# A change to a kernel

A Trainium2 kernel in Tile. Each change is traced through the code before it is run; then its result is given, and at the end why.

## The inputs

From the reference program:

~~~python
kernel_name = 'mk_adj_preln_d4_adj_64_1af81e'
~~~

The reference program's inputs, by name, type and shape:

~~~text
x: float32 [4096, 64]
adj: float32 [4096, 4096]
L0_gnn_r: float32 [1]
L0_gnn_w_att: float32 [128, 1]
L0_gnn_b_att: float32 [1]
L1_gnn_W: float32 [128, 64]
L1_gnn_b: float32 [64]
L2_gnn_W: float32 [2, 128, 64]
L3_gnn_weight: float32 [64, 64]
L3_gnn_bias: float32 [64]
~~~

## The kernel

This version passes the check below. Parts that the changes do not touch are left out, as marked.

~~~python
from contextlib import ExitStack
import concourse.bass as bass
import concourse.tile as tile
from concourse import mybir
from concourse._compat import with_exitstack
F32 = mybir.dt.float32
BF16 = mybir.dt.bfloat16
FP8 = mybir.dt.float8e4
I16 = mybir.dt.int16
I32 = mybir.dt.int32
U32 = mybir.dt.uint32
AF = mybir.ActivationFunctionType
ALU = mybir.AluOpType
AX = mybir.AxisListType
P = 128
N = 4096
D = 64
NCH = N // P
QW = 1024
NQ = N // QW
NB = QW // 512
QCH = QW // P
GC = 2
# ... lines 24 to 33 left out
UNIT = 2.0**7
UNIT_F = 2.0**23
NW = N // 16
NS = 4
LB = 4
NV = 24
NO = 4
# ... lines 41 to 46 stand in the diff
    V, S, G, T = nc.vector, nc.scalar, nc.gpsimd, nc.tensor
    keep = ctx.enter_context(tc.tile_pool(name="keep", bufs=1))
    adjp = ctx.enter_context(tc.tile_pool(name="adjp", bufs=3))
    psum = ctx.enter_context(tc.tile_pool(name="psum", bufs=1, space=bass.MemoryType.PSUM))
    def mm_bank(name):
        return psum.tile([P, 512], F32, tag="mm", bufs=4, name=name)
    def acc_banks(q, name):
        return [psum.tile([P, 512], F32, tag=f"acc{NB * (q % 2) + b}", name=f"{name}{q}_{b}") for b in range(NB)]
    def load_adj(q, g, name):
        t = adjp.tile([P, GC, QW], F32, tag="adj", name=f"{name}_adj{q}_{g}")
# ... lines 57 to 76 left out
    b1_t = keep.tile([P, D], F32, name="b1_t")
    nc.scalar.dma_start(b1_t, b1[None, :].to_broadcast([P, D]))
# ... lines 79 to 83 left out
    V.tensor_scalar(ident, diff, 0.0, None, op0=ALU.is_equal)
# ... lines 85 to 103 left out
    def layernorm_relu(pool, h, name):
# ... lines 105 to 114 left out
        _, inv = root(pool, var, NCH, name)
        V.tensor_mul(cen, cen, over_d(inv))
        V.tensor_scalar_max(h, cen, 0.0)
    def transpose_rows(dst, src, cols, name):
        for m in range(NCH // 4):
            pt = mm_bank(f"{name}_t{m}")
            for k in range(4):
                T.transpose(pt[:cols, k * P : (k + 1) * P], src[:, 4 * m + k, :], ident)
            if m % 2:
                V.tensor_copy(dst[:, m * 512 : (m + 1) * 512], pt[:cols, :])
            else:
                S.copy(dst[:, m * 512 : (m + 1) * 512], pt[:cols, :])
    def adj_product(stat, cols, name, done):
        for q in range(NQ):
            acc = acc_banks(q, name)
            for g in range(NG):
                a = load_adj(q, g, name)
                for c in range(GC):
                    n = g * GC + c
                    for b in range(NB):
                        T.matmul(
                            acc[b][:cols, :], stat[:, n, :cols], a[:, c, b * 512 : (b + 1) * 512],
                            start=(n == 0), stop=(n == NCH - 1),
                        )
            done(q, acc)
    with tc.tile_pool(name="l0", bufs=1) as l0:
# ... lines 141 to 159 left out
        V.tensor_scalar(kap_t, c_t, MIN_NORM, T_SMALL2, op0=ALU.mult, op1=ALU.max)
# ... lines 161 to 163 left out
        with tc.tile_pool(name="l0s", bufs=1) as l0s:
# ... lines 165 to 174 left out
            tn, _ = root(l0s, pn, NCH, "pn")
# ... lines 176 to 183 left out
            S.activation(lb, y1, AF.Ln, scale=-1.0, bias=two_t)
# ... lines 185 to 213 left out
        def work(tag, name, **kw):
            return l0w.tile([P, GC, QW], F32, tag=tag, name=name, **kw)
        def stage1(q, g, st):
            st["w"] = load_adj(q, g, "l0")
            den, gap = work("t1", f"den{q}_{g}"), work("t2", f"gap{q}_{g}")
            pr, y, e = work("t3", f"pr{q}_{g}"), work("t4", f"y{q}_{g}"), work("t5", f"e{q}_{g}")
            st.update(den=den, gap=gap, pr=pr, y=y, e=e)
            for c in range(GC):
                n = g * GC + c
                for b in range(NB):
                    i0 = q * QW + b * 512
                    pd = mm_bank(f"pd{q}_{n}_{b}")
                    T.matmul(pd, lden[:, n * P : (n + 1) * P], rhs[: D + 2, i0 : i0 + 512], start=True, stop=True)
                    pg = mm_bank(f"pg{q}_{n}_{b}")
                    T.matmul(pg, ldis[:, n * P : (n + 1) * P], rhs[: D + 2, i0 : i0 + 512], start=True, stop=True)
                    at = (slice(None), c, slice(b * 512, (b + 1) * 512))
                    V.tensor_scalar_max(den[at], pd, MIN_NORM)
                    V.scalar_tensor_tensor(gap[at], den[at], kap_t, pg, op0=ALU.mult, op1=ALU.max)
                G.tensor_mul(pr[:, c, :], gap[:, c, :], den[:, c, :])
                S.activation(y[:, c, :], pr[:, c, :], AF.Abs_reciprocal_sqrt, bias=floor[:, n : n + 1])
# ... lines 234 to 243 left out
        def stage3(q, g, st, left_bc, acc):
            sig = work("sg", f"sg{q}_{g}", bufs=1)
            for c in range(GC):
                y1, la, lb = (st[k][:, c, :] for k in ("den", "pr", "e"))
                S.activation(la, y1, AF.Ln)
                S.activation(lb, y1, AF.Ln, scale=-1.0, bias=two_t)
            for c in range(GC):
                n = g * GC + c
                S.activation(sig[:, c, :], left_bc, AF.Sigmoid, bias=right[:, n : n + 1])
# ... lines 253 to 266 left out
        def finish(q, acc):
            vt = l0w.tile([D + 1, QW], F32, tag="vt", bufs=1, name=f"vt{q}")
            for b in range(NB):
                S.copy(vt[:, b * 512 : (b + 1) * 512], acc[b][: D + 1, :])
            for m in range(QCH // 4):
                pt = mm_bank(f"vut{q}_{m}").rearrange("p (k d) -> p k d", k=4)
                for k in range(4):
                    col = (4 * m + k) * P
                    T.transpose(pt[:, k, : D + 1], vt[:, col : col + P], ident[: D + 1, : D + 1])
                n = q * QCH + 4 * m
                S.copy(vu[:, n : n + 4, :], pt[:, :, : D + 1])
        steps = [(q, g) for q in range(NQ) for g in range(NG)]
        state, lefts, accs = {}, {}, {}
        with tc.tile_pool(name="l0w", bufs=2) as l0w:
            for k in range(len(steps) + 1):
                if k < len(steps):
                    q, g = steps[k]
                    if g == 0:
                        lefts[q] = l0w.tile([P, QW], F32, tag="left", name=f"left{q}")
                        for b in range(NB):
                            i0 = q * QW + b * 512
                            pb = mm_bank(f"pl{q}_{b}")
                            T.matmul(pb, sel, rhs[:, i0 : i0 + 512], start=True, stop=True)
                            V.tensor_copy(lefts[q][:, b * 512 : (b + 1) * 512], pb)
                    state[k] = {}
                    stage1(q, g, state[k])
                if k > 0:
# ... lines 294 to 296 left out
                    stage3(q, g, state.pop(k - 1), lefts[q], accs[q])
                    if g == NG - 1:
                        finish(q, accs[q])
                if k < len(steps):
                    stage2(*steps[k], state[k])
        with tc.tile_pool(name="l0e", bufs=1) as l0e:
# ... lines 303 to 344 left out
            _, ien = root(l0e, a, NCH, "en")
# ... lines 346 to 350 left out
    lw = ctx.enter_context(tc.tile_pool(name="lw", bufs=2))
# ... lines 352 to 354 left out
    layernorm_relu(ls, ha[:, :, :D], "ln1")
# ... lines 356 to 359 left out
    def l1_done(q, acc):
# ... lines 361 to 363 left out
        for b in range(NB):
            at = slice(b * 512, (b + 1) * 512)
            i0 = q * QW + b * 512
            V.tensor_add(ag[:D, at], acc[b][:D, :], h_t[:, i0 : i0 + 512])
            S.copy(ag[D : D + 1, at], acc[b][D : D + 1, :])
# ... lines 369 to 375 left out
        for m in range(QCH // 4):
            pz = mm_bank(f"pz1_{q}_{m}").rearrange("p (k s e) -> p k s e", k=4, s=2)
# ... lines 378 to 385 left out
        V.tensor_add(z, z, along_d(b1_t, QCH))
# ... lines 387 to 392 left out
        _, inr = root(lw, nr, QCH, f"nr{q}")
# ... lines 394 to 396 left out
    adj_product(ha, D + 1, "l1", l1_done)
    cur = lp.tile([P, NCH, D], F32, tag="h", name="h2")
    layernorm_relu(ls, cur, "ln2")
    for hop in range(2):
# ... lines 401 to 403 left out
        def l2_done(q, acc, hop=hop, cur_t=cur_t, nxt=nxt):
            ag = lw.tile([D + 1, QW], F32, tag="ag", name=f"ag2_{hop}_{q}")
            for b in range(NB):
                V.tensor_copy(ag[:D, b * 512 : (b + 1) * 512], acc[b][:D, :])
            pz = mm_bank(f"pz2_{hop}_{q}").rearrange("p (k e) -> p k e", k=QCH)
# ... lines 409 to 414 left out
            if nxt is not None:
# ... lines 416 to 442 left out
    for q in range(NQ):
        acc = acc_banks(q, "l3")
        cnt = [mm_bank(f"cnt{q}_{b}") for b in range(NB)]
        pend = None
        def product(item):
            n, wt = item
            for b in range(NB):
                T.matmul(
                    acc[b][:D, :], supp[:, n, :], wt[:, b * 512 : (b + 1) * 512],
                    start=(n == NCH - 1), stop=(n == 0),
                )
        for g in reversed(range(NG)):
            a = load_adj(q, g, "l3")
            mask = lw.tile([P, GC, QW], BF16, tag="mask", name=f"mask{q}_{g}")
            V.tensor_scalar(mask, a, 0.0, None, op0=ALU.not_equal)
            for c in reversed(range(GC)):
                n = g * GC + c
                first, last = n == NCH - 1, n == 0
                wt = lw.tile([P, QW], F32, tag="wt", bufs=3, name=f"wt{q}_{n}")
                for b in range(NB):
                    T.matmul(
                        cnt[b], tri, mask[:, c, b * 512 : (b + 1) * 512],
                        start=first, stop=last, skip_group_check=True,
                    )
                if pend is not None:
                    product(pend)
# ... lines 469 to 479 left out
        product(pend)
# ... lines 481 to 490 left out
def neighbours(ctx, tc, x_in, x, sh, adj_t, adj8, a8, over):
    nc = tc.nc
    V, S, G, T = nc.vector, nc.scalar, nc.gpsimd, nc.tensor
    l0 = ctx.enter_context(tc.tile_pool(name="l0", bufs=1))
    l0w = ctx.enter_context(tc.tile_pool(name="l0w", bufs=2))
    l0e = ctx.enter_context(tc.tile_pool(name="l0e", bufs=1))
    strm = ctx.enter_context(tc.tile_pool(name="strm", bufs=3))
    dram = ctx.enter_context(tc.tile_pool(name="dram0", bufs=1, space=bass.MemoryType.DRAM))
    psum = ctx.enter_context(tc.tile_pool(name="psum0", bufs=1, space=bass.MemoryType.PSUM))
    def block(name):
        return l0w.tile([P, 8, D], F32, tag="block", bufs=4, name=name)
    def load(b, v):
        a = strm.tile([P, 4, 512], F32, tag="a", name=f"a0_{b}_{v}")
# ... lines 504 to 510 left out
    io = l0.tile([P, 512], F32, name="io")
    G.iota(io, pattern=[[1, 512]], base=1, channel_multiplier=0, allow_small_or_imprecise_dtypes=True)
    noff = l0.tile([P, LB, 16], F32, name="noff")
    G.iota(
        noff, pattern=[[2 * N, LB], [0, 16]], base=1 - 127 * NCH, channel_multiplier=0,
# ... lines 516 to 525 left out
    V.tensor_scalar(pr_i, pidx, 15, None, op0=ALU.bitwise_and)
    V.tensor_scalar(pc_i, pidx, 4, None, op0=ALU.logical_shift_right)
    V.tensor_scalar_add(pc_f, pc_i, 1.0)
    V.tensor_scalar(cc, io[:, :8], pc_f, None, op0=ALU.is_equal)
    V.tensor_scalar(pr_i, pr_i, 127 + 8, None, op0=ALU.add)
    V.tensor_scalar(pr_i, pr_i, 23, None, op0=ALU.logical_shift_left)
# ... lines 532 to 534 left out
    V.tensor_scalar(pr_i, pidx, 7, 5, op0=ALU.bitwise_and, op1=ALU.logical_shift_left)
    V.tensor_scalar(pc_i, pidx, 3, None, op0=ALU.logical_shift_right)
# ... lines 537 to 539 left out
    V.tensor_scalar_add(io128, io[:, :P], -1.0)
    before = l0.tile([P, P], BF16, name="before")
    V.tensor_scalar(before, sh.diff, 0.0, None, op0=ALU.is_gt)
# ... lines 543 to 553 left out
    V.tensor_scalar(kap_t, c_t, MIN_NORM, T_SMALL2, op0=ALU.mult, op1=ALU.max)
# ... lines 555 to 568 left out
        V.scalar_tensor_tensor(y, e, 5.0, y, op0=ALU.add, op1=ALU.mult)
# ... lines 570 to 573 left out
    def drain(gen):
        try:
            while True:
                next(gen)
        except StopIteration as end:
            return end.value
# ... lines 580 to 592 left out
    def row_stage(beside):
        st, var, right, left = row("st"), row("var"), row("right"), row("left")
        cens = []
        for m in range(NQ):
            beside()
            V.tensor_reduce(st[:, rows_of(m)], x[:, rows_of(m), :], AX.X, ALU.add)
            V.tensor_scalar_mul(st[:, rows_of(m)], st[:, rows_of(m)], 1.0 / D)
            cen, sq = l0w.tile([P, 8, D], F32, tag="cen", bufs=4, name=f"cen{m}"), block(f"sq{m}")
# ... lines 601 to 603 left out
            cens.append(cen)
        V.tensor_scalar(var, var, 1.0 / D, LN_EPS, op0=ALU.mult, op1=ALU.add)
        _, inv = sh.root(l0, var, NCH, "ln0")
        for m in range(NQ):
            beside()
# ... lines 609 to 620 left out
        V.tensor_scalar(tcl, tcl, rc_t, T_MAX, op0=ALU.mult, op1=ALU.min)
        V.tensor_scalar_add(y1, tcl, 1.0)
        S.activation(la, y1, AF.Ln)
        S.activation(lb, y1, AF.Ln, scale=-1.0, bias=two_t)
        V.tensor_scalar(iv, iv, irc_t, 0.5, op0=ALU.mult, op1=ALU.mult)
# ... lines 626 to 630 left out
        for m in range(NQ):
# ... lines 632 to 636 left out
        V.tensor_mul(left, left, la)
        V.tensor_scalar_add(tab[:, :, D + 4], left, sh.batt_t)
        nc.scalar.dma_start(rows_d[1:, :].rearrange("(p n) w -> p n w", p=P), tab)
    def row_rest():
        V.tensor_scalar(beta, x2, negc_t, 1.0, op0=ALU.mult, op1=ALU.add)
        V.tensor_scalar_max(clipb, beta, MIN_NORM)
    keys = {}
# ... lines 644 to 650 stand in the diff
            a = load(b, at)
            if b < EARLY:
                S.copy(a8[b][:, 4 * at : 4 * at + 4, :], a, saturate=False)
            else:
                f8 = strm.tile([P, 4, 512], FP8, tag="f8", name=f"f8_{b}_{at}")
                S.copy(f8, a, saturate=False)
                nc.scalar.dma_start(adj8[b][:, 4 * at : 4 * at + 4, :], f8.bitcast(BF16))
# ... lines 658 to 665 left out
        kt = l0w.tile([P, 512], F32, tag="kt", name=f"kt{u}")
        S.activation(kt, pk, AF.Identity, bias=num[:, part : part + 1])
        for k in range(LB):
            T.transpose(
                keys[b][k // 2][:, k % 2, part * P : part * P + P], kt[:, k * P : (k + 1) * P], sh.ident
            )
        yield
    flags = l0.tile([P, NR, 4], F32, name="flags")
    V.memset(flags, 0.0)
    idx = [l0.tile([P, LB, NS], U32, name=f"idx{b}") for b in range(NR)]
    ovx = [l0.tile([P, NO], U32, name=f"ovx{b}") for b in range(NR)]
    own = [l0.tile([P, NO], U32, name=f"own{b}") for b in range(NR)]
    rows_at = [l0.tile([P, NO], F32, name=f"rows_at{b}") for b in range(NR)]
    turned = [0]
    def lists(nb):
        def tile_(tag, shape, dt=F32):
            return l0e.tile([P] + shape, dt, tag=tag, name=f"{tag}_{nb}")
        k16 = tile_("k16", [LB, 16])
        scr = tile_("scr", [NW])
        for k in range(LB):
            kk = keys[nb][k // 2][:, k % 2, :]
# ... lines 687 to 690 left out
        turned[0] = nb + 1
        V.tensor_reduce(flags[:, nb, 0:1], k16[:, :, 15], AX.X, ALU.max)
        V.tensor_scalar(flags[:, nb, 0:1], flags[:, nb, 0:1], 256.0, None, op0=ALU.is_ge)
        yield 0.3
        ki, wi = tile_("ki", [LB, 16], I32), tile_("wi", [LB, 16], I32)
        wf, vf = tile_("wf", [LB, 16]), tile_("vf", [LB, 16])
        V.tensor_copy(ki, k16)
        V.tensor_scalar(wi, ki, NW - NCH, 4, op0=ALU.bitwise_and, op1=ALU.logical_shift_left)
# ... lines 699 to 702 left out
        V.tensor_scalar(wi, ki, 8, None, op0=ALU.logical_shift_right)
        V.tensor_copy(vf, wi)
        yield 0.8
        cand = tile_("cand", [LB, 3, 16])
# ... lines 707 to 713 left out
        V.tensor_reduce(flags[:, nb, 1:2], vf, AX.XY, ALU.max)
        j8 = tile_("j8", [LB, 8])
        for k in range(LB):
            V.max(j8[:, k, :], cand[:, k].rearrange("p l w -> p (l w)"))
            if k % 2:
                yield 0.4
        ji = tile_("ji", [LB, NS], I32)
        V.tensor_copy(ji, j8[:, :, :NS])
# ... lines 722 to 728 stand in the diff
        V.tensor_mul(rem, rem, cr)
        yield 0.8
        ov, om = tile_("ov", [NV]), tile_("om", [NV])
        rf = rem.rearrange("p k w -> p (k w)")
        for v in range(0, NV, 8):
            V.max(ov[:, v : v + 8], rf)
            if v + 8 < NV:
                V.match_replace(rf, ov[:, v : v + 8], rf, 0.0)
            yield 0.7
        cnt, cnb, at0 = tile_("cnt", [1]), tile_("cnb", [1], BF16), tile_("at0", [1])
        mv = tile_("mv", [2 * NV + 2], BF16)
# ... lines 740 to 746 stand in the diff
        V.tensor_copy(mv[:, 2 * NV + 1 :], p_f)
        V.tensor_copy(flags[:, nb, 2:3], ov[:, NV - 1 : NV])
        yield 1.5
        bi, end = tile_("bi", [1], I32), tile_("end", [1])
        from_, mine = tile_("from", [512], BF16), tile_("mine", [512], BF16)
        V.tensor_copy(at0, pb[:, :1])
        V.tensor_scalar(from_, io, at0, None, op0=ALU.is_gt)
        V.tensor_add(end, at0, cnt)
        V.scalar_tensor_tensor(mine, io, end, from_, op0=ALU.is_le, op1=ALU.mult)
        yield 1.4
        V.tensor_copy(bi, at0)
# ... lines 758 to 764 stand in the diff
        yield 0.7
        got, ei, ti = tile_("got", [NO, 2]), tile_("ei", [NO], I32), tile_("ti", [NO], I32)
        tf, ef, rw = tile_("tf", [NO]), tile_("ef", [NO]), rows_at[nb]
        its, num2 = tile_("its", [NO, NV]), tile_("num2", [NO, 2, NV])
        V.tensor_copy(got, pe[:, :, 2 * NV :])
        V.tensor_scalar(ti, got[:, :, 0], -1.0, p_f, op0=ALU.mult, op1=ALU.add)
        V.tensor_scalar(ti, ti, P - 1, None, op0=ALU.bitwise_and)
        V.tensor_copy(tf, ti)
        yield 0.7
        V.tensor_tensor(its, io128[:, None, :NV].to_broadcast([P, NO, NV]), bc(tf, NV), op=ALU.is_equal)
        V.tensor_mul(
            num2, pe[:, :, : 2 * NV].rearrange("p c (t s) -> p c t s", t=2),
            its[:, :, None, :].to_broadcast([P, NO, 2, NV]),
# ... lines 778 to 780 left out
        yield 1.3
        V.tensor_scalar(ti, ei, 2 * N - 1, None, op0=ALU.bitwise_and)
        V.tensor_scalar_min(ovx[nb], ti, N)
        V.tensor_scalar(ti, ei, 13, None, op0=ALU.logical_shift_right)
        V.tensor_scalar(ef, tf, 0.0, None, op0=ALU.is_gt)
        V.scalar_tensor_tensor(rw, got[:, :, 1], float(NCH), ti, op0=ALU.mult, op1=ALU.add)
        V.scalar_tensor_tensor(rw, rw, float(1 + LB * nb), ef, op0=ALU.add, op1=ALU.mult)
# ... lines 788 to 793 stand in the diff
    NE = LB * NS + NO
    es, hi, s_e, x2e, lfe = {}, {}, {}, {}, {}
    def fetch(dst, at):
        G.indirect_dma_start(
            out=dst, out_offset=None, in_=rows_d, in_offset=bass.IndirectOffsetOnAxis(ap=at, axis=0)
        )
    def gather_slots(nb):
        g, q = divmod(nb, 2)
        if q == 0:
            es[g] = l0w.tile([P, 2, NE, TW], F32, tag="es", name=f"es{g}")
            hi[g] = l0w.tile([P, 2, NO, TW], F32, tag="hi", name=f"hi{g}")
        for k in range(LB):
            for s in range(NS):
                fetch(es[g][:, q, k * NS + s, :], idx[nb][:, k, s : s + 1])
    def gather_packed(nb):
        g, q = divmod(nb, 2)
        for c in range(NO):
            fetch(es[g][:, q, LB * NS + c, :], ovx[nb][:, c : c + 1])
        for c in range(NO):
            fetch(hi[g][:, q, c, :], own[nb][:, c : c + 1])
    def chunk(nb):
        g, q = divmod(nb, 2)
        tiles = slice(LB * nb, LB * nb + LB)
        if q == 0:
            s_e[g] = l0w.tile([P, 2, NE], F32, tag="s_e", name=f"s_e{g}")
            x2e[g] = l0w.tile([P, 2, NE], F32, tag="x2e", name=f"x2e{g}")
            lfe[g] = l0w.tile([P, 2, NE], F32, tag="lfe", name=f"lfe{g}")
        ns = LB * NS
        pd = l0e.tile([P, NE, D], F32, tag="pd", name=f"pd{nb}")
        e, own_ = es[g][:, q], hi[g][:, q]
        V.tensor_mul(
            pd[:, :ns, :].rearrange("p (k s) d -> p k s d", k=LB),
            e[:, :ns, :D].rearrange("p (k s) d -> p k s d", k=LB),
            h[:, tiles, None, :].to_broadcast([P, LB, NS, D]),
        )
        for dst, col in ((x2e, D + 1), (lfe, D + 4)):
            S.copy(
                dst[g][:, q, :ns].rearrange("p (k s) -> p k s", k=LB),
                tab[:, tiles, col : col + 1].to_broadcast([P, LB, NS]),
            )
            S.copy(dst[g][:, q, ns:], own_[:, :, col])
        yield 1.2
        V.tensor_mul(pd[:, ns:, :], e[:, ns:, :D], own_[:, :, :D])
        V.tensor_reduce(s_e[g][:, q, :], pd, AX.X, ALU.add)
        yield 1.9
    def weights(se, e_g, x2i, lf, name):
        nk, ns = se.shape[1:]
        def tile_(tag):
            return l0e.tile([P, nk, ns], F32, tag=f"{tag}{nk}_{ns}", name=f"{tag}{name}")
        xj, right, floor = e_g[:, :, :, D + 1], e_g[:, :, :, D + 2], e_g[:, :, :, D + 3]
        den, gap, pr, y, e, w = (tile_(t) for t in ("den", "gap", "pr", "y", "e", "w"))
        V.tensor_scalar(gap, se, m2c_t, None, op0=ALU.mult)
        V.tensor_mul(den, xj, x2i)
        yield 0.4
        V.scalar_tensor_tensor(den, den, c2_t, gap, op0=ALU.mult, op1=ALU.add)
        V.tensor_add(pr, xj, x2i)
        yield 0.4
        V.tensor_scalar(den, den, 1.0, MIN_NORM, op0=ALU.add, op1=ALU.max)
        V.scalar_tensor_tensor(pr, pr, c_t, gap, op0=ALU.mult, op1=ALU.add)
# ... lines 853 to 855 left out
        V.scalar_tensor_tensor(gap, den, kap_t, pr, op0=ALU.mult, op1=ALU.max)
# ... lines 857 to 867 left out
        V.scalar_tensor_tensor(y, e, 5.0, y, op0=ALU.add, op1=ALU.mult)
        yield 0.2
        V.scalar_tensor_tensor(gap, y, 0.375, gap, op0=ALU.mult, op1=ALU.mult)
# ... lines 871 to 875 left out
        S.activation(pr, den, AF.Ln)
        S.activation(e, den, AF.Ln, scale=-1.0, bias=two_t)
        yield 0.2
        V.scalar_tensor_tensor(den, den, -1.0, gap, op0=ALU.add, op1=ALU.subtract)
        V.tensor_sub(pr, pr, e)
        yield 0.4
        V.scalar_tensor_tensor(pr, den, -2.0, pr, op0=ALU.mult, op1=ALU.add)
# ... lines 883 to 889 stand in the diff
            s_e[g][:, part, :], es[g][:, part, :, :], x2e[g][:, part, :], lfe[g][:, part, :], f"{g}_{q0}"
        )
        if q0 == 0:
# ... lines 893 to 906 stand in the diff
                T.matmul(
                    pv.rearrange("p (k e) -> p k e", k=LB), sh.ident, slots[:, s], start=(s == 0), stop=False,
                    skip_group_check=True,
                )
# ... lines 911 to 921 stand in the diff
        rows = slice(g * 8 + k0, g * 8 + k1)
        pv = vs[g][:, k0:k1, :]
        hh, xi, cb = h[:, rows, :], x2[:, rows], clipb[:, rows]
        def t1(name):
            return l0e.tile([P, nk], F32, tag=f"f_{name}{nk}", name=f"f_{name}{g}_{k0}")
        def fblock(name):
            return block(f"f_{name}{g}_{k0}")[:, :nk, :]
        def sum_d(o, a):
            V.tensor_reduce(o, a, AX.X, ALU.add)
        t, sup = fblock("t"), l0e.tile([P, 8, D], F32, tag="f_sup", name=f"f_sup{g}_{k0}")[:, :nk, :]
        a, fac, u2, den, f, y2, xy, hs = (t1(k) for k in ("a", "fac", "u2", "den", "f", "y2", "xy", "hs"))
        V.tensor_mul(t, hh, pv[:, :, :D])
# ... lines 934 to 937 left out
        V.tensor_mul(sup, pv[:, :, :D], bc(f, D))
        yield 1.4
        V.scalar_tensor_tensor(a, a, m2c_t, pv[:, :, D], op0=ALU.mult, op1=ALU.add)
# ... lines 941 to 954 left out
        iun = yield from inv_root(a, nk, f"un{g}_{k0}")
        V.tensor_mul(a, a, iun)
        V.reciprocal(den, cb)
        V.scalar_tensor_tensor(a, a, rc_t, den, op0=ALU.mult, op1=ALU.mult)
        S.activation(f, a, AF.Tanh)
        yield 0.5
        V.scalar_tensor_tensor(f, f, irc_t, iun, op0=ALU.mult, op1=ALU.mult)
# ... lines 962 to 966 left out
        V.tensor_scalar(a, xy, twoc_t, 1.0, op0=ALU.mult, op1=ALU.add)
# ... lines 968 to 970 left out
        V.scalar_tensor_tensor(den, den, c2_t, a, op0=ALU.mult, op1=ALU.add)
        V.scalar_tensor_tensor(a, y2, c_t, a, op0=ALU.mult, op1=ALU.add)
# ... lines 973 to 996 left out
        ien = yield from inv_root(y2, nk, f"en{g}_{k0}")
# ... lines 998 to 1000 left out
        V.tensor_mul(a, a, ien)
        V.tensor_mul(f, f, ien)
        yield 0.3
        t = fblock("o")
        V.tensor_mul(t, hh, bc(a, D))
        V.tensor_mul(sup, sup, bc(f, D))
        yield 1.4
# ... lines 1008 to 1014 stand in the diff
        packed = [0]
# ... lines 1016 to 1070 stand in the diff
    V, S, G, T = nc.vector, nc.scalar, nc.gpsimd, nc.tensor
    ident, diff, b1_t, b3_t, wab, w3_t, root = sh.ident, sh.diff, sh.b1_t, sh.b3_t, sh.wab, sh.w3_t, sh.root
    def over_d(a, n=NCH):
        return a[:, :, None].to_broadcast([P, n, D])
    def along_d(w, n=NCH):
        return w[:, None, :].to_broadcast([P, n, D])
    def sum_d(out_, a):
        V.tensor_reduce(out_, a, AX.X, ALU.add)
    GR = 8
    res = ctx.enter_context(tc.tile_pool(name="res", bufs=1))
    lw = ctx.enter_context(tc.tile_pool(name="lw", bufs=2))
    psum = ctx.enter_context(tc.tile_pool(name="psum2", bufs=1, space=bass.MemoryType.PSUM))
    for b in range(EARLY, NR):
        a8.append(res.tile([P, NCH, 512], FP8, name=f"a8_{b}"))
# ... lines 1085 to 1088 left out
    y3s = [res.tile([P, NCH, 3 * D + 2], BF16, name=f"y3_{s}") for s in "ab"]
    def bank(tag, name, bufs=2):
        return psum.tile([P, 512], F32, tag=tag, bufs=bufs, name=name)
    def group(m):
        return slice(m * GR, (m + 1) * GR)
    def ln_group(m, name):
        cen = lw.tile([P, GR, D], F32, tag="ln_h", name=f"{name}_h{m}")
        sh.ln_group(lw, x[:, group(m), :], cen, f"{name}_{m}")
        return cen
    def weigh(m, h, y3, w, name, bias=None):
        nw = D if w is None else w.shape[-1]
        pt = bank("t", f"{name}_t{m}").rearrange("p (k i) -> p k i", k=4)
        for k in range(4):
            T.transpose(pt[:, k, :], h[:, 2 * k : 2 * k + 2, :].rearrange("p k d -> p (k d)"), ident)
        ht = lw.tile([P, 4, P], F32, tag="ht", name=f"{name}_h{m}")
        S.copy(ht, pt)
        if nw == D:
            pu = bank("u", f"{name}_u{m}")
            for k in range(4):
                T.matmul(pu[:, k * P : (k + 1) * P], ht[:, k, :], w3_t, start=True, stop=True)
            outs = [(pu.rearrange("p (k e) -> p k e", k=GR), slice(m * GR, m * GR + GR))]
        else:
            pus = [bank("u", f"{name}_u{m}_{s}").rearrange("p (k e) -> p k e", k=4) for s in range(2)]
            for k in range(GR):
                half = slice(k % 2 * D, k % 2 * D + D)
                T.matmul(pus[k % 2][:, k // 2, :], ht[half, k // 2, :], w[half, :], start=True, stop=True)
            outs = [(pus[s], slice(m * GR + s, m * GR + GR, 2)) for s in range(2)]
        for pu, rows in outs:
            n = pu.shape[1]
            yy = pu[:, :, :D]
            S.copy(y3[:, rows, 0:D], yy)
            rest = lw.tile([P, n, D], F32, tag=f"rest{n}", bufs=8 // n, name=f"{name}_r{rows.start}")
            V.tensor_sub(rest, yy, y3[:, rows, 0:D])
            S.copy(y3[:, rows, D : 2 * D], rest)
            V.tensor_sub(y3[:, rows, 2 * D : 3 * D], rest, y3[:, rows, D : 2 * D])
            if nw > D:
                if bias is None:
                    S.copy(base[:, rows, :], pu[:, :, D:])
                else:
                    V.tensor_add(base[:, rows, :], pu[:, :, D:], along_d(bias, n))
    def both(k):
# ... lines 1130 to 1136 stand in the diff
            agg = lw.tile([P, GR, D], F32, tag="agg", bufs=3, name=f"{name}_agg{m}")
            accs = {}
            def part(k, chunks):
                n = m * GR + k
                if k // 2 not in accs:
                    accs[k // 2] = bank("acc", f"{name}_acc{n}", bufs=4).rearrange("p (k e) -> p k e", k=2)
                acc = accs[k // 2][:, k % 2, :cols]
                for c in chunks:
                    T.matmul(
                        acc, a8[n // 4][:, c, n % 4 * P : (n % 4 + 1) * P], y3[:, c, :cols],
                        start=(c == first[0] and k % 2 == 0), stop=(c == last[-1] and not itself),
                        skip_group_check=True,
                    )
            def end(k):
                if itself:
                    n = m * GR + k
                    T.matmul(
                        accs[k // 2][:, k % 2, :cols], idb, y3[:, n, :cols], start=False, stop=True,
                        skip_group_check=True,
                    )
# ... lines 1157 to 1164 stand in the diff
                    end(k)
                continue
            for k in range(GR):
                part(k, first)
                part(k, last)
                end(k)
                if k == 5:
                    beside(order[at - 1])
    with tc.manual_schedule(
        engines={mybir.EngineType.PE, mybir.EngineType.DVE, mybir.EngineType.Activation, mybir.EngineType.Pool}
    ):
        tri_f = res.tile([P, P], F32, name="tri_f")
        tri = res.tile([P, P], BF16, name="tri")
        fill_f = res.tile([P, P], F32, name="fill_f")
        fill = res.tile([P, P], BF16, name="fill")
        low_t = res.tile([P, 1], F32, name="low_t")
        V.memset(low_t, -(128.0 - MAX_NEIGH) * UNIT)
        V.tensor_scalar(tri_f, diff, 0.0, -UNIT, op0=ALU.is_lt, op1=ALU.mult)
        V.scalar_tensor_tensor(tri, ident, 128.0 * UNIT, tri_f, op0=ALU.mult, op1=ALU.add)
        V.tensor_scalar(fill_f, diff, 0.0, -UNIT, op0=ALU.is_gt, op1=ALU.mult)
# ... lines 1185 to 1193 stand in the diff
            dg = dgs[m]
            joined(acc, agg[:, 2 * k2 : 2 * k2 + 2, :])
            V.tensor_scalar_max(dg[:, 2 * k2 : 2 * k2 + 2], acc[:, :, 3 * D], 1.0)
            if k2 < GR // 2 - 1:
                return
            rows = group(m)
            V.reciprocal(dg, dg)
            z = agg
            V.tensor_mul(z, z, over_d(dg, GR))
            V.tensor_add(z, z, base[:, rows, :])
            V.tensor_scalar_max(z, z, 0.0)
            sq = lw.tile([P, GR, D], F32, tag="sq", name=f"zsq{m}")
            S.activation(sq, z, AF.Square)
            nr = lw.tile([P, GR], F32, tag="nr", name=f"nr{m}")
            sum_d(nr, sq)
            V.tensor_scalar_max(nr, nr, L2_EPS * L2_EPS)
            _, inr = root(lw, nr, GR, f"nr{m}")
            V.tensor_mul(z, z, over_d(inr, GR))
            V.tensor_add(x[:, rows, :], x[:, rows, :], z)
# ... lines 1213 to 1221 stand in the diff
            pair = agg[:, 2 * k2 : 2 * k2 + 2, :]
            joined(acc, pair)
            V.tensor_add(pair, pair, base[:, m * GR + 2 * k2 : m * GR + 2 * k2 + 2, :])
            if k2 == GR // 2 - 1:
                S.activation(agg, agg, AF.Tanh)
                aggs[m] = agg
                return True
        def second_y(m):
            weigh(m, aggs[m], y3s[0], both(2), "l2b")
        product(
            y3s[1], 3 * D, "l2a", up, lambda: weigh(NQ - 1, hs[NQ - 1], y3s[1], both(1), "l2"), up, hop, second_y
        )
        def l2b_done(m, k2, acc, agg):
            if hop(m, k2, acc, agg):
                V.tensor_add(x[:, group(m), :], x[:, group(m), :], agg)
                hs[m] = ln_group(m, "ln3")
                V.tensor_add(x[:, group(m), :], x[:, group(m), :], along_d(b3_t, GR))
        def third_y(m):
            weigh(m, hs[m], y3s[1], None, "l3")
        product(y3s[0], 3 * D, "l2b", up, lambda: second_y(NQ - 1), down, l2b_done, third_y)
        y3 = y3s[1]
        def weighted(q, accs, item):
            c, wts = item
            for k in range(8):
                T.matmul(
                    accs[k // 2][:, k % 2, : 3 * D], wts[k // 4][:, (k % 4) * P : (k % 4 + 1) * P].bitcast(BF16),
                    y3[:, c, : 3 * D], start=(c == NCH - 1 and k % 2 == 0), stop=(c == 0), skip_group_check=True,
                )
        for q in range(NQ):
            accs = [bank("acc", f"l3_acc{q}_{k}", bufs=4).rearrange("p (k e) -> p k e", k=2) for k in range(4)]
            cnt = [bank("t" if b else "u", f"cnt{q}_{b}") for b in range(2)]
            pend = None
            for c in reversed(range(NCH)):
# ... lines 1255 to 1258 left out
                wts = [lw.tile([P, 512], I16, tag=f"wt{b}", bufs=3, name=f"wt{q}_{c}_{b}") for b in range(2)]
                if pend is not None:
# ... lines 1261 to 1265 left out
                S.activation(wts[1], cnt[1], AF.Relu, bias=low_t)
# ... lines 1267 to 1270 left out
            rows = slice(q * GR, (q + 1) * GR)
            agg = lw.tile([P, GR, D], F32, tag="agg", bufs=3, name=f"l3_agg{q}")
            for k2 in range(4):
                joined(accs[k2], agg[:, 2 * k2 : 2 * k2 + 2, :])
            z = lw.tile([P, GR, D], F32, tag="sq", name=f"z3_{q}")
            V.scalar_tensor_tensor(z, agg, 2.0**27, x[:, rows, :], op0=ALU.mult, op1=ALU.add)
            nc.sync.dma_start(out[:, rows, :], z)
class Shared:
    def __init__(self, ctx, tc, x_in, r_in, w_att, b_att, w1, b1, w2, w3, b3):
        nc = tc.nc
        self.nc = nc
        keep = ctx.enter_context(tc.tile_pool(name="keep", bufs=1))
        self.x = keep.tile([P, NCH, D], F32, name="x")
        self.r_t = keep.tile([P, 1], F32, name="r_t")
        nc.scalar.dma_start(self.r_t, r_in[None, :].to_broadcast([P, 1]))
        self.batt_t = keep.tile([P, 1], F32, name="batt_t")
        nc.scalar.dma_start(self.batt_t, b_att[None, :].to_broadcast([P, 1]))
        self.wl_t = keep.tile([P, D], F32, name="wl_t")
        nc.scalar.dma_start(self.wl_t, w_att[:D, :].rearrange("d o -> o d").to_broadcast([P, D]))
        self.wr_t = keep.tile([P, D], F32, name="wr_t")
        nc.scalar.dma_start(self.wr_t, w_att[D:, :].rearrange("d o -> o d").to_broadcast([P, D]))
        self.wab = keep.tile([P, 3, 2, D], F32, name="wab")
        self.w3_t = keep.tile([P, P], F32, name="w3_t")
        nc.vector.memset(self.w3_t, 0.0)
        for half in (slice(0, D), slice(D, P)):
            for s in range(2):
                nc.scalar.dma_start(self.wab[half, 0, s, :], w1[(1 - s) * D : (2 - s) * D, :])
            nc.scalar.dma_start(self.wab[half, 1:3, :, :], w2.rearrange("k (s d) e -> d k s e", s=2))
            nc.scalar.dma_start(self.w3_t[half, half], w3)
        self.b1_t = keep.tile([P, D], F32, name="b1_t")
        nc.scalar.dma_start(self.b1_t, b1[None, :].to_broadcast([P, D]))
        self.b3_t = keep.tile([P, D], F32, name="b3_t")
        nc.scalar.dma_start(self.b3_t, b3[None, :].to_broadcast([P, D]))
        self.diff = keep.tile([P, P], F32, name="diff")
        nc.gpsimd.iota(
            self.diff, pattern=[[1, P]], base=0, channel_multiplier=-1, allow_small_or_imprecise_dtypes=True
        )
        self.ident = keep.tile([P, P], F32, name="ident")
        nc.vector.tensor_scalar(self.ident, self.diff, 0.0, None, op0=ALU.is_equal)
    def root(self, pool, a, n, name):
        V, S = self.nc.vector, self.nc.scalar
# ... lines 1312 to 1321 left out
    def ln_group(self, pool, xx, h, name, block=None):
        V, S = self.nc.vector, self.nc.scalar
        st = pool.tile([P, 8], F32, tag="ln_st", name=f"{name}_st")
        if block is None:
            def block(k):
                return pool.tile([P, 8, D], F32, tag="ln_b", name=k)
        cen, sq = block(f"{name}_c"), block(f"{name}_sq")
        V.tensor_reduce(st, xx, AX.X, ALU.add)
        V.tensor_scalar_mul(st, st, 1.0 / D)
        V.tensor_sub(cen, xx, st[:, :, None].to_broadcast([P, 8, D]))
        S.activation(sq, cen, AF.Square)
        var = pool.tile([P, 8], F32, tag="ln_v", name=f"{name}_v")
        V.tensor_reduce(var, sq, AX.X, ALU.add)
        V.tensor_scalar(var, var, 1.0 / D, LN_EPS, op0=ALU.mult, op1=ALU.add)
        _, inv = self.root(pool, var, 8, name)
        V.tensor_mul(cen, cen, inv[:, :, None].to_broadcast([P, 8, D]))
        V.tensor_scalar_max(h, cen, 0.0)
@with_exitstack
def tile_gnn_stack(ctx: ExitStack, tc: tile.TileContext, x_in, adj_t, r_in, w_att, b_att, w1, b1, w2, w3, b3, out):
# ... lines 1341 to 1344 left out
    with ExitStack() as quick:
        dram = quick.enter_context(tc.tile_pool(name="dram", bufs=1, space=bass.MemoryType.DRAM))
        adj8 = {b: dram.tile([P, NCH, 256], BF16, name=f"adj8_{b}") for b in range(EARLY, NR)}
# ... lines 1348 to 1350 left out
        with ExitStack() as first:
            neighbours(first, tc, x_in, sh.x, sh, adj_t, adj8, a8, over)
        with tc.tile_pool(name="psumf", bufs=1, space=bass.MemoryType.PSUM) as pf:
# ... lines 1354 to 1364 left out
def kernel(x, adj, L0_gnn_r, L0_gnn_w_att, L0_gnn_b_att, L1_gnn_W, L1_gnn_b, L2_gnn_W, L3_gnn_weight, L3_gnn_bias):
# ... lines 1366 to 1382 left out
    for name, a in given.items():
        a = np.ascontiguousarray(a)
        arrays[f"in_{name}"] = a
        args.append(nc.dram_tensor(f"in_{name}", a.shape, mybir.dt.from_np(a.dtype), kind="ExternalInput").ap())
    args.append(nc.dram_tensor("out_0", (P, NCH, D), F32, kind="ExternalOutput").ap())
# ... lines 1388 to 1391 left out
~~~

## The check

Each version is built for the chip and then run in the instruction-level simulator with its race detector on. The run must end, and the outputs must be finite and agree with the reference within bounds. A version can fail by a data race, a semaphore race, a deadlock, NaN or inf, wrong values, a read of memory that it has not written, or a refusal by the build. The simulator fills memory that was never written with NaN and refuses most reads of bytes that still belong to an earlier tile. Tile gives a tile its slot at its first write; tiles of one tag take their slots in the order in which the code first writes them, while other ready work may be reordered; a deadlock over slots is found when the kernel is built. The race detector takes semaphore waits and drains, with what follows from them, as order. Queue order serves between TensorE's matmuls and transposes, except in the row-tile case below; on another engine it does not order a compute instruction's write after an earlier compute instruction's read, whatever the distance. It also counts as data races, when nothing orders them, two engines on one PSUM bank and 32-partition quadrant, reads included; two matmuls from different row tiles of one tiling mode into one bank and quadrant; and two Pool instructions in which different Q7 cores both read or both write the same 16 partitions, the cores being counted from each operand's start partition. A wait on an engine's compute instruction covers its earlier compute instructions. Most reads of SBUF or PSUM bytes last written under another tensor's name are refused, padding included.

## Change 1, to the kernel above

~~~diff
--- before.py
+++ after.py
@@ -41,6 +41,9 @@
 DQ = D + 1
 TW = D + 5
 NR = N // 512
+HOLD, FETCH = -1.0, 1000.0
+STREAM_AT, PACE_MB, PACKED = 7.0, 3.55, 5.0
+ROWS_AT, PACE_DMA, LANDED, SUMMED, BACKLOG, SLOW = 46.0, 1.27, 5.0, 6.0, 20.0, 1.1
 EARLY = 3
 def general(ctx, tc, x_in, adj_t, r_in, w_att, b_att, w1, b1, w2, w3, b3, out):
     nc = tc.nc
@@ -644,7 +647,7 @@
     def pack(u):
         b, part = divmod(u, 2)
         if part == 0:
-            keys[b] = [psum.tile([P, 2, NW], F32, tag="k", bufs=2, name=f"keys{b}_{s}") for s in range(2)]
+            keys[b] = [psum.tile([P, 2, NW], F32, tag="k", bufs=4, name=f"keys{b}_{s}") for s in range(2)]
         pk = psum.tile([P, 512], F32, tag="pk", bufs=2, name=f"pk{u}")
         for v in range(4):
             at = part * 4 + v
@@ -722,7 +725,9 @@
         V.tensor_scalar(ji, ji, 2 * N - 1, None, op0=ALU.bitwise_and)
         V.tensor_scalar_min(idx[nb], ji, N)
         yield 0.6
+        yield HOLD
         gather_slots(nb)
+        yield FETCH + PACE_DMA * LB * NS
         rem = tile_("rem", [LB, 48])
         cr = cand.rearrange("p k l w -> p k (l w)")
         V.tensor_tensor(rem, cr, j8[:, :, NS - 1 : NS].to_broadcast([P, LB, 48]), op=ALU.is_lt)
@@ -740,7 +745,7 @@
         V.tensor_scalar(om, ov, 0.0, None, op0=ALU.is_gt)
         V.tensor_reduce(cnt, om, AX.X, ALU.add)
         V.tensor_copy(cnb, cnt)
-        pb = psum.tile([P, 512], F32, tag="s", bufs=2, name=f"pb{nb}")
+        pb = psum.tile([P, 512], F32, tag="s", bufs=1, name=f"pb{nb}")
         T.matmul(pb[:, :1], before, cnb, start=True, stop=True)
         V.tensor_copy(mv[:, :NV], ov)
         V.tensor_sub(mv[:, NV : 2 * NV], ov, mv[:, :NV])
@@ -758,7 +763,7 @@
         V.tensor_scalar(bi, bi, P - 1, None, op0=ALU.bitwise_and)
         V.tensor_copy(mv[:, 2 * NV : 2 * NV + 1], bi)
         V.tensor_scalar(flags[:, nb, 3:4], end, float(NO * P), 0.0, op0=ALU.subtract, op1=ALU.max)
-        pc = psum.tile([P, 512], F32, tag="s", bufs=2, name=f"pc{nb}")
+        pc = psum.tile([P, 512], F32, tag="s", bufs=1, name=f"pc{nb}")
         pe = pc[:, : NO * (2 * NV + 2)].rearrange("p (c e) -> p c e", c=NO)
         for c in range(NO):
             T.matmul(pe[:, c, :], mine[:, c * P : (c + 1) * P], mv, start=True, stop=True, skip_group_check=True)
@@ -788,6 +793,7 @@
         V.tensor_scalar_min(own[nb], rw, float(N))
         yield 1.3
         gather_packed(nb)
+        yield FETCH + PACE_DMA * 2 * NO
         V.scalar_tensor_tensor(rw, ti, float(P), got[:, :, 1], op0=ALU.mult, op1=ALU.add)
         V.scalar_tensor_tensor(rw, rw, 1.0, ef, op0=ALU.add, op1=ALU.mult)
         yield 0.4
@@ -883,7 +889,12 @@
         V.tensor_mul(w, w, pr)
         yield 0.4
         return w
-    vs, summed = {}, set()
+    vs, spot = {}, {}
+    def spots(nb):
+        spot[nb] = l0w.tile([P, NO, 512], F32, tag="spot", name=f"spot{nb}")
+        for c in range(NO):
+            V.tensor_scalar(spot[nb][:, c, :], io, rows_at[nb][:, c : c + 1], None, op0=ALU.is_equal)
+            yield 0.48
     def sums(g, q0, q1):
         part = slice(q0, q1)
         w = yield from weights(
@@ -893,14 +904,10 @@
             vs[g] = l0w.tile([P, 8, DQ], F32, tag="vs", name=f"vs{g}")
         for q in range(q0, q1):
             nb = 2 * g + q
-            spot = l0w.tile([P, NO, 512], F32, tag="spot", name=f"spot{nb}")
-            for c in range(NO):
-                V.tensor_scalar(spot[:, c, :], io, rows_at[nb][:, c : c + 1], None, op0=ALU.is_equal)
-                yield 0.4
             ek = es[g][:, q, :, :DQ]
             V.tensor_mul(ek, ek, bc(w[:, q - q0, :], DQ))
             yield 1.5
-            bank = psum.tile([P, 512], F32, tag="v", bufs=2, name=f"v{nb}")
+            bank = psum.tile([P, 512], F32, tag="v", bufs=1, name=f"v{nb}")
             pv = bank[:, : LB * DQ]
             slots = es[g][:, q, : LB * NS, :DQ].rearrange("p (k s) e -> p s k e", k=LB)
             for s in range(NS):
@@ -911,11 +918,10 @@
             for c in range(NO):
                 for k in range(LB):
                     T.matmul(
-                        pv[:, k * DQ : (k + 1) * DQ], spot[:, c, k * P : (k + 1) * P],
+                        pv[:, k * DQ : (k + 1) * DQ], spot[nb][:, c, k * P : (k + 1) * P],
                         es[g][:, q, LB * NS + c, :DQ], start=False, stop=(c == NO - 1 and k == LB - 1),
                         skip_group_check=True,
                     )
-            summed.add(nb)
             S.copy(vs[g][:, q * LB : q * LB + LB, :], pv.rearrange("p (k e) -> p k e", k=LB))
     def finish(g, k0, k1):
         nk = k1 - k0
@@ -1008,7 +1014,6 @@
         V.tensor_add(sup, sup, t)
         V.tensor_add(x[:, rows, :], x[:, rows, :], sup)
         yield 1.4
-    PACE_MB, PACE_DMA, LANDED, SLOW = 3.6, 1.27, 8.0, 1.1
     engines = {mybir.EngineType.PE, mybir.EngineType.DVE, mybir.EngineType.Activation, mybir.EngineType.Pool}
     with tc.manual_schedule(engines=engines):
         units = [pack(u) for u in range(2 * NR)]
@@ -1016,55 +1021,80 @@
         def pack_one():
             next(units[packed[0] // 4])
             packed[0] += 1
+        def arrives(m):
+            return STREAM_AT + PACE_MB * (m + 1)
         def can_pack():
             b, v = divmod(packed[0], 8)
-            return b < NR and (v < 3 or turned[0] >= b)
+            return b < NR and (v < 3 or turned[0] >= b - 1)
         row_stage(pack_one)
-        now, pool_at = 44.0, 52.0
-        arrived = [38.0 + PACE_MB * (m - 8) for m in range(8 * NR)]
-        listed, begun, chunks = 0, [], 0
-        landed, side = [], []
-        todo = [lists(nb) for nb in range(NR)]
-        ends = []
-        row_rest_done = False
-        follow = {
-            1: [sums(0, 0, 2), finish(0, 0, 8)],
-            3: [sums(1, 0, 2), finish(1, 0, 8)],
-            5: [sums(2, 0, 2), finish(2, 0, 8)],
-            6: [sums(3, 0, 1)],
-            7: [sums(3, 1, 2), finish(3, 0, 8)],
-        }
-        pending = []
-        while listed < NR or pending or side:
-            while can_pack() and arrived[packed[0]] <= now + 1.0:
+        row_rest()
+        clock = {"now": ROWS_AT, "pool": ROWS_AT + 6.0}
+        landed, freed, done = {}, {}, set()
+        def list_ready(nb):
+            return arrives(8 * nb + 7) + PACKED if packed[0] >= 8 * nb + 8 else None
+        def list_hold(nb):
+            g = nb // 2
+            return freed.get(g - 2) if g > 1 else 0.0
+        def list_done(nb):
+            landed[nb] = clock["pool"] + LANDED
+        def sums_done(nb):
+            if nb % 2:
+                freed[nb // 2] = clock["now"] + SUMMED
+        def after(*names):
+            return lambda nb: clock["now"] if all(n in done for n in names) else None
+        class Job:
+            def __init__(self, kind, nb, gen, ready, end=None):
+                self.kind, self.nb, self.gen, self.ready, self.end = kind, nb, gen, ready, end
+                self.held = False
+        queues = {k: [] for k in ("list", "chunk", "sum", "spot", "finish")}
+        for nb in range(NR):
+            g, q = divmod(nb, 2)
+            queues["list"].append(Job("list", nb, lists(nb), list_ready, list_done))
+            queues["chunk"].append(Job("chunk", nb, chunk(nb), landed.get))
+            queues["spot"].append(Job("spot", nb, spots(nb), after(("list", nb))))
+            if g == NQ - 1:
+                queues["sum"].append(
+                    Job("sum", nb, sums(g, q, q + 1), after(("chunk", nb), ("spot", nb)), sums_done)
+                )
+            elif q:
+                need = [(k, n) for k in ("chunk", "spot") for n in (nb - 1, nb)]
+                queues["sum"].append(Job("sum", nb, sums(g, 0, 2), after(*need), sums_done))
+            if q:
+                queues["finish"].append(Job("finish", nb, finish(g, 0, 8), after(("sum", nb))))
+        while any(queues.values()):
+            now = clock["now"]
+            while can_pack() and arrives(packed[0]) <= now + 1.0:
                 pack_one()
-            job = None
-            if listed < NR and packed[0] >= 8 * (listed + 1):
-                job = todo[listed]
-            elif pending and pending[0][1] <= now and (pending[0][0] < 4 or pending[0][0] // 2 * 2 - 3 in summed):
-                job = pending[0][2]
-            elif side:
-                job = side[0]
-            if job is None:
-                times = [max(t, now) for _, t, _ in pending[:1]]
+            hungry = clock["pool"] - now < BACKLOG
+            order = ["list", "chunk", "sum", "spot", "finish"] if hungry else ["chunk", "sum", "list", "spot", "finish"]
+            heads = [queues[k][0] for k in order if queues[k]]
+            times = []
+            for job in heads:
+                at = list_hold(job.nb) if job.held else job.ready(job.nb)
+                if at is not None:
+                    times.append((max(at, now), job))
+            runs = [job for at, job in times if at <= now]
+            if not runs:
+                waits = [at for at, _ in times]
                 if can_pack():
-                    times.append(arrived[packed[0]])
-                now = max(now + 0.1, min(times))
+                    waits.append(arrives(packed[0]))
+                clock["now"] = max(now + 0.1, min(waits))
                 continue
+            job = runs[0]
+            job.held = False
             try:
-                now += SLOW * next(job)
+                step = next(job.gen)
+                if step == HOLD:
+                    job.held = True
+                elif step >= FETCH:
+                    clock["pool"] = max(clock["pool"], now) + step - FETCH
+                else:
+                    clock["now"] = now + SLOW * step
             except StopIteration:
-                if side and job is side[0]:
-                    side.pop(0)
-                elif pending and job is pending[0][2]:
-                    nb = pending.pop(0)[0]
-                    side.extend(follow.get(nb, []))
-                else:
-                    if listed == 0:
-                        row_rest()
-                    pool_at = max(pool_at, now) + PACE_DMA * (LB * NS + 2 * NO)
-                    pending.append((listed, pool_at + LANDED, chunk(listed)))
-                    listed += 1
+                queues[job.kind].pop(0)
+                done.add((job.kind, job.nb))
+                if job.end is not None:
+                    job.end(job.nb)
         V.tensor_reduce(over, flags.rearrange("p b f -> p (b f)"), AX.X, ALU.add)
 def layers123(ctx, tc, x, sh, adj8, a8, out):
     nc = tc.nc
@@ -1130,7 +1160,7 @@
         return wab[:, k, :, :].rearrange("d s e -> d (s e)")
     def joined(acc, agg):
         V.tensor_reduce(agg, acc[:, :, : 3 * D].rearrange("p k (s d) -> p k d s", s=3), AX.X, ALU.add)
-    def product(y3, cols, name, made, tail, order, done, beside, itself=False):
+    def product(y3, cols, name, made, tail, order, done, beside, itself=False, behind={}):
         first = [c for m in made[:-1] for c in range(m * GR, m * GR + GR)]
         last = range(made[-1] * GR, made[-1] * GR + GR)
         for at, m in enumerate(order):
@@ -1157,8 +1187,11 @@
                 if k % 2 == 1:
                     done(m, k // 2, accs[k // 2], agg)
             if at == 0:
-                for k in range(GR):
-                    part(k, first)
+                for g in made[:-1]:
+                    for k in range(GR):
+                        part(k, range(g * GR, g * GR + GR))
+                    if g in behind:
+                        behind[g]()
                 tail()
                 for k in range(GR):
                     part(k, last)
@@ -1185,9 +1218,11 @@
         V.scalar_tensor_tensor(fill, ident, -129.0 * UNIT, fill_f, op0=ALU.mult, op1=ALU.add)
         hs = {}
         V.memset(y3s[0][:, :, 3 * D : 3 * D + 1], 1.0)
-        for m in range(NQ - 1):
+        dgs = {}
+        def first_y(m):
             weigh(m, ln_group(m, "ln1"), y3s[0], both(0), "l1", bias=b1_t)
-        dgs = {}
+        first_y(0)
+        first_y(1)
         def l1_done(m, k2, acc, agg):
             if k2 == 0:
                 dgs[m] = lw.tile([P, GR], F32, tag="dg", name=f"dg{m}")
@@ -1213,9 +1248,9 @@
             hs[m] = ln_group(m, "ln2")
         up, down = list(range(NQ)), list(reversed(range(NQ)))
         product(
-            y3s[0], 3 * D + 1, "l1", up,
-            lambda: weigh(NQ - 1, ln_group(NQ - 1, "ln1"), y3s[0], both(0), "l1", bias=b1_t),
+            y3s[0], 3 * D + 1, "l1", up, lambda: None,
             up, l1_done, lambda m: weigh(m, hs[m], y3s[1], both(1), "l2"), itself=True,
+            behind={0: lambda: first_y(2), 1: lambda: first_y(3)},
         )
         aggs = {}
         def hop(m, k2, acc, agg):
~~~

### Trace

1. Hunks in order.
   - Constants HOLD, FETCH, STREAM_AT, PACE_MB and so on.
   - PSUM tag "k" goes from 2 to 4 buffers.
   - `lists` gains `yield HOLD` and two FETCH yields.
   - PSUM tag "s" goes from 2 to 1 (`pb`, `pc`).
   - The writes of `spot` move out of `sums` into a generator `spots(nb)`, still in `l0w`, tag "spot".
   - PSUM tag "v" goes from 2 to 1.
   - `can_pack` admits one more block of keys.
   - The issuing loop becomes five job queues driven by a modelled clock; `row_rest` moves earlier.
   - In `layers123`, the first products are split by group, with `first_y(2)` and `first_y(3)` placed through `behind`.

2. PSUM total. One "k" tile is 2*256*4 = 2048 bytes, one bank. Before: k 2, pk 2, s 2, v 2 = 8. After: 4 + 2 + 1 + 1 = 8. The Trainium skill gives 8 banks of 2 KiB per partition, so it fits.

3. Does "k" with 4 buffers agree with `turned[0] >= b - 1`? Block b takes two slots, so keys[2] reuse those of keys[0]. Their first transpose comes after the fourth load, the step with v = 3, which needs turned >= 1. `turned[0] = nb + 1` is set after `lists(0)` has read its keys. For b = 7, turned >= 6 means `lists(5)` is past its reads. The slots are free in issue order, which closes it.

4. Can "s" with one buffer block? `pb` is read by `V.tensor_copy(at0, pb[:, :1])`, and `pc` is first written after `mine` is made from `at0`. `pc` is last read by the `got` and `num2` lines, before the next `lists` starts, because only the head of the list queue runs. No cycle. Tag "v" is the same kind: each bank is emptied by `S.copy(vs[g]...)` before the next `sums` step writes it.

5. Tag "es", two buffers by g. `gather_slots(4)` writes es[2] over es[0], whose readers are `chunk(0)`, `chunk(1)` and `sums(0, 0, 2)`. `list_hold(4)` returns `freed.get(0)`, None until `sums_done(1)`. The hold keeps the list back until those readers are issued. "hi", "s_e", "x2e" and "lfe" follow behind the same gate.

6. Tag "spot", two buffers from `l0w`. spot[0] and spot[1] fill both slots. Their only readers are the matmuls with `spot[nb][:, c, k * P : (k + 1) * P]` in `sums(0, 0, 2)`. spot[2] takes spot[0]'s slot at its first write. Which is issued first, `spots(2)` or `sums(0, 0, 2)`? The old code wrote spot inside `sums`, so the readers of each always followed at once. Now `spots(nb)` is gated only by `after(("list", nb))`; nothing names the sum of an earlier group.

7. The clock decides, so run it. Call the time of a list before HOLD a (partly in omitted lines). After HOLD the printed yields are 0.8, three of 0.7, 1.5, 1.4, 0.7, 0.7, 1.3, 1.3, then 0.4: 10.2, times SLOW 1.1 = 11.2. Omitted lines 778 to 780 end one call and leave room for very little more.
   - List 0: ready at 7 + 28.4 + 5 = 40.4, so it starts at 46. Slots are fetched at 46 + a; with a at least 6 the pool clock becomes 66.3 + a. The packed fetch adds 1.27*8 = 10.2: 76.5 + a. landed[0] is 81.5 + a.
   - List 1: ready at 7 + 56.8 + 5 = 68.8. Its slots are fetched at about 68.8 + a, when the pool is still busy, so the pool goes to 76.5 + a + 30.5 = 107 + a. landed[1] = 112 + a.
   - List 2: ready at 7 + 3.55*24 + 5 = 97.2, done at about 97.2 + a + 11.2 = 108.4 + a.
   With a below 6, the pool starts at 52 and landed[1] is 118, while list 2 ends before 114.4. Either way list 2 ends before `chunk(1)` may start, by some 3.6.

8. At 108.4 + a, the heads are examined. List 3 is ready only at 125.6 or later. `chunk(1)` has its time in the future. The sum for nb = 1 needs ("chunk", 1) in `done`: None. `spots(2)` is ready, as ("list", 2) is done and spots 0 and 1 ran earlier. `finish` is None. `runs` holds only `spots(2)`, in either value of `hungry`. It takes 4*0.48*1.1 = 2.1, so all four writes are issued before 112 + a.
   Could spot 1 or chunk 0 delay list 2 enough? Spot 1 needs about 2.1 and chunk 0 about 3.4, after list 1 ends at about 80.4 + a; with a near 10 they end near 96, before 97.2. Even an overlap would add little unless a is much larger, and list 2 is issued first when hungry.

9. Follow the consequence. Inside `tc.manual_schedule`, DVE is among the engines whose issue order is the traced one. DVE's `V.tensor_scalar(spot[2]...)` needs spot[0]'s slot. That slot is released when the PE matmuls of `sums(0, 0, 2)` have read spot[0]. Those matmuls come after `V.tensor_mul(ek, ek, bc(w...))` and the `weights` chain on DVE, which are traced later on the same DVE queue. The Trainium skill says VectorE's queue is strict FIFO. So DVE waits for PE, and PE for a later DVE instruction: a cycle.

10. Remaining places. "vs" has two buffers and `finish` has the lowest priority; `sums` for group 2 writes vs[2] over vs[0], with no gate on `finish(0)`. This is a second possible cycle of the same kind, dependent on spare time. In `layers123`, `first_y(2)` follows the group-0 partial products and `first_y(3)` follows group 1; group 2 rows are written before `part` reads them, and `tail` is empty with group 3 made before `last`. The `start` flag still falls on c = 0 with even k, once per pair bank: odd k follows it with its columns clear. That closes.

11. Forecast: the riskiest place is the "spot" slot. The arithmetic of the printed clock puts the third tile's first write ahead of the first tile's readers, which ends in a slot deadlock found at the build. The only softness is the yields in the omitted lines.

Verdict before the run: it deadlocks (chance of passing: 13 in 100).

### Result

The version deadlocked.

~~~text
DeadlockException: Deadlock detected!
Tile spot2_1235 (needed by I-1236, InstTensorScalarPtr from kernel.py::896) is waiting for a slot of tag 'spot' of pool 'l0w' (bufs=2); all of that tag's slots are held by spot0_926, spot1_1218.
Tile a0_4_5_1344 (needed by I-1345, InstDMACopy from kernel.py::507) is waiting for a slot of tag 'a' of pool 'strm' (bufs=3); all of that tag's slots are held by a0_4_2_1275, a0_4_3_1290, a0_4_4_1322.
If the tiles on a line above must be live at the same time, raise bufs= for their tag or give some of them another tag.
  line 1423, in kernel: with tile.TileContext(nc) as tc:
~~~

## Trying a fix

Steps 6 to 9 found this: spot2_1235, written by I-1236, needs a 'spot' slot (bufs=2) while spot0_926 and spot1_1218 await `sums(0, 0, 2)`. The a0_4_5_1344 line is likely fallout. Spots need a gate on the earlier group's sum; step 10's "vs" needs one on `finish`.

~~~diff
--- before.py
+++ after.py
@@ -1052,12 +1052,14 @@
             queues["list"].append(Job("list", nb, lists(nb), list_ready, list_done))
             queues["chunk"].append(Job("chunk", nb, chunk(nb), landed.get))
-            queues["spot"].append(Job("spot", nb, spots(nb), after(("list", nb))))
+            read = [("sum", 2 * g - 1)] if g > 0 else []
+            drained = [("finish", 2 * g - 3)] if g > 1 else []
+            queues["spot"].append(Job("spot", nb, spots(nb), after(("list", nb), *read)))
             if g == NQ - 1:
                 queues["sum"].append(
-                    Job("sum", nb, sums(g, q, q + 1), after(("chunk", nb), ("spot", nb)), sums_done)
+                    Job("sum", nb, sums(g, q, q + 1), after(("chunk", nb), ("spot", nb), *drained), sums_done)
                 )
             elif q:
                 need = [(k, n) for k in ("chunk", "spot") for n in (nb - 1, nb)]
-                queues["sum"].append(Job("sum", nb, sums(g, 0, 2), after(*need), sums_done))
+                queues["sum"].append(Job("sum", nb, sums(g, 0, 2), after(*need, *drained), sums_done))
             if q:
                 queues["finish"].append(Job("finish", nb, finish(g, 0, 8), after(("sum", nb))))
~~~

Spots 2 and 3 now follow sum 1, 4 and 5 follow sum 3, 6 and 7 follow sum 5, so each reused slot has its readers issued. Sums of groups 2 and 3 follow finish 1 and finish 3, which read the old "vs". The gates point only to earlier groups, so the job loop should not run dry, and no buffer is added. The remaining risk is a hidden fault in left-out lines, from the new interleaving of jobs or in `layers123`. Chance of passing: 80 in 100.

The patched version passed the check.

The run confirms that the patched version builds and passes. It was not run on a chip. The patch cures the "spot" fault and keeps the job queues; the sums of groups 2 and 3 can no longer be issued before or among the steps of `finish` of groups 0 and 1 respectively. The cause's "needs one on `finish`" is not proven: no run had the "spot" gate alone. More buffers for "vs" might be another way. "likely fallout" is a guess.

## Why change 1 failed

The rule that decides the case is that a tile's first write waits for the last reader of the tile whose slot it takes, so under a manual schedule that reader must not depend on work queued behind the write. The message shows the wait for a slot; the strict FIFO of VectorE comes from the Trainium skill's PSUM page. Before the change the spot writes sat inside `sums`, each nb followed by its readers.

On a chip. The build stops while the instructions are being ordered, so no program exists and nothing reaches a chip.

The trace in hindsight. The forecast was right. Steps 6, 7 and 9 decided it. Step 8 is false in "spots 0 and 1 ran earlier" for spot 1: the two ids 1218 and 1235 are 17 apart, while `lists(2)` alone issues 24 fetches, and a runnable list goes before a spot in both orders. So spot 1 followed list 2, likely because the left-out yields make a larger than assumed. Step 8's "`runs` holds only `spots(2)`" falls with it: when list 2 ended, `spots(1)` was still in the spot queue, and `spots(2)` came after it. By the step's own clock the two would then end at about 112.6 + a, so "all four writes are issued before 112 + a" falls as well; the deadlock needs only the first write. In step 8 "80.4 + a" should be 80.0 + a (68.8 + 11.2). The margin of 3.6 in step 7 rests on left-out lines; the message settles the order. Step 10's `vs` doubt showed in no message; the patched version orders those sums after `finish`, so whether it would have closed a cycle stays untested.

To carry over. When writes of a rotating tile move out of the routine that reads it into a separately issued job, check that the readers of the tile whose slot it takes do not depend on work queued behind that write, since under a manual schedule the traced order of one engine can close a cycle.
